# A change to a kernel

A Trainium2 kernel in raw Bass. Each change is traced through the code before it is run; then its result is given, and at the end why.

## The inputs

The reference program's inputs, by name, type and shape:

~~~text
x: float32 [8, 512, 256]
ctx_1024: float32 [8, 512, 256]
mask_BxSxS2_if1: int32 [8, 512, 512]
L0_ffn_gate_w: float32 [8, 256]
L0_ffn_gate_up_proj: float32 [8, 2048, 256]
L0_ffn_down_proj: float32 [8, 256, 1024]
L1_xattn_Wq: float32 [256, 256]
L1_xattn_bq: float32 [256]
L1_xattn_Wk: float32 [256, 256]
L1_xattn_bk: float32 [256]
L1_xattn_Wv: float32 [256, 256]
L1_xattn_bv: float32 [256]
L1_xattn_Wo: float32 [256, 256]
L1_xattn_bo: float32 [256]
L1_ffn_Wq: float32 [256, 512]
L1_ffn_Wkv: float32 [256, 1024]
L1_ffn_Ws: float32 [256, 8]
L1_ffn_Wo: float32 [8, 64, 256]
L1_ffn_bo: float32 [8, 256]
~~~

## The kernel

This version passes the check below. Parts that the changes do not touch are left out, as marked.

~~~python
from contextlib import ExitStack
import concourse.bass as bass
from concourse import mybir
ALU = mybir.AluOpType
ACT = mybir.ActivationFunctionType
AX = mybir.AxisListType
F32 = mybir.dt.float32
BF16 = mybir.dt.bfloat16
F32R = mybir.dt.float32r
I32 = mybir.dt.int32
U32 = mybir.dt.uint32
P = 128
B, S, D = 8, 512, 256
KC = D // P
TB = S // P
NT = B * TB
E, F = 8, 1024
FC = F // P
TOPK = 2
XT = 2 * P
MAXT = NT * TOPK * P // XT + E - 1
EPS = 1e-5
HEADS, DK = 16, 16
G, HG = 4, 4
SH, SDK, STOP = 8, 64, 3
# ... lines 26 to 29 left out
    def sb(self, name, shape, dt=F32):
        return self.ctx.enter_context(self.nc.sbuf_tensor(f"{self.tag}_{name}", shape, dt))
    def ps(self, name, shape, dt=F32):
        return self.ctx.enter_context(self.nc.psum_tensor(f"{self.tag}_{name}", shape, dt))
    def sem(self, name):
        self.sems.append(self.ctx.enter_context(self.nc.semaphore(f"{self.tag}_{name}")))
        return self.sems[-1]
# ... lines 37 to 66 left out
        mv = m.sb("mv", [P, NT, 2])
        std = m.sb("std", [P, NT])
        rstd = m.sb("rstd", [P, NT])
# ... lines 70 to 76 left out
        qk = m.sb("qk", [P, KC, 1])
        ex = m.sb("ex", [P, KC, S])
        at = m.sb("at", [P, 2, KC, S])
        negmax = m.sb("negmax", [P, KC * B])
# ... lines 81 to 84 left out
        wk, wv, bk = m.sb("wk", [P, KC, D]), m.sb("wv", [P, KC, D]), m.sb("bk", [P, KC])
# ... lines 86 to 134 left out
            def rest(b, c):
                pe.wait_ge(kh_ready, b * KC + c + 1)
                pe.matmul(kv[c][:, :], minus[:, :], kp[:, b % 2, 0, c, :], start=False, stop=True, skip_group_check=True).then_inc(kl_full, 1)
# ... lines 138 to 265 left out
            def add(b, par):
                dve.wait_ge(att_ready, b + 1)
                dve.tensor_tensor(x[:, bass.ds(b * TB, TB), :], att[par][:, :, :], x[:, bass.ds(b * TB, TB), :], ALU.add).then_inc(x_added, 1)
                dve.wait_ge(x_added, b + 3)
                for i in range(TB):
                    dve.bn_stats(stats[:, bass.ds(b * TB + i, 1), :], x[:, bass.ds(b * TB + i, 1), :]).then_inc(st2_done, 1)
# ... lines 272 to 290 left out
    for w, part in blocks:
        last = pool.tensor_tensor(part[:, 0, :].rearrange("p (t n) -> p t n", n=P), w.rearrange("p (t n) -> p t n", n=P),
                                  ones[:, :].rearrange("p (a n) -> p a n", a=1).to_broadcast([P, 4, P]), ALU.mult)
    last.then_inc(heads_done, 1)
    pool.wait_ge(heads_done, e + 1)
    for w, part in blocks:
        last = pool.tensor_tensor(part[:, 1, :], w, part[:, 0, :].bitcast(F32), ALU.subtract)
# ... lines 298 to 301 left out
        mv = m.sb("mv", [P, NT, 2])
        std, rstd, eps = m.sb("std", [P, NT]), m.sb("rstd", [P, NT]), m.sb("eps", [P, 1])
        zeros = m.sb("zeros", [P, 4 * D])
        gateT = m.sb("gateT", [P, KC, E])
        xt = m.sb("xt", [P, 2, KC, P])
# ... lines 307 to 328 left out
        xn_ready, xtp_ready, xt_ready, lg_ready, lg_out = (m.sem("xn_ready"), m.sem("xtp_ready"), m.sem("xt_ready"),
                                                           m.sem("lg_ready"), m.sem("lg_out"))
# ... lines 331 to 455 left out
def experts(nc, io, rows, outs, ident, ones, tile_at, bias, flag, raw, parts, w_in, heads_done, w_ready, done_sems):
    with ExitStack() as ctx:
        m = Names(nc, ctx, "ex")
        gu_p, dn_p = parts
        H = XT // P
        xin = m.sb("xin", [P, H, D])
        xp = m.sb("xp", [P, 2, KC, XT], F32R)
# ... lines 463 to 477 left out
        x_in, xtp_ready, xh_ready, xl_ready, g_ready, s_ready, u_ready, h_ready, hh_ready, hl_ready, yp_ready, y_ready, stored = (
            m.sem(n) for n in ("x_in", "xtp_ready", "xh_ready", "xl_ready", "g_ready", "s_ready", "u_ready", "h_ready",
                               "hh_ready", "hl_ready", "yp_ready", "y_ready", "stored"))
        block = ctx.enter_context(nc.Block())
        Q = FC // 2
        PIECES = B * S // P
# ... lines 484 to 545 left out
            def head():
                act.copy(xp[:, 0, :, :], xtp[:, :, :]).then_inc(xh_ready, 1)
# ... lines 548 to 584 left out
            def low(n, q):
                dve.wait_ge(hh_ready, n)
                dve.tensor_tensor(hp[:, 1, 2 * q:2 * q + 2, :], h[:, 2 * q:2 * q + 2, :], hp[:, 0, 2 * q:2 * q + 2, :].bitcast(F32),
                                  ALU.subtract).then_inc(hl_ready, 1)
# ... lines 589 to 611 left out
def cross_attention(nc, io, outs, x, weight, place, ident, ones, bias, flag, q_d, k_d, v_d, weights, w_in):
    with ExitStack() as ctx:
        m = Names(nc, ctx, "ca")
        HALF, RM = P // 2, 3 * DK
        wq, wo, bq, bv, bo = (weights[n] for n in ("wq", "wo", "bq", "bv", "bo"))
# ... lines 617 to 622 left out
        st6, mv, rstd, wk1 = m.sb("st6", [P, TB, 6]), m.sb("mv", [P, TB, 2]), m.sb("rstd", [P, TB]), m.sb("wk1", [P, 5, TB])
        xn, xT = m.sb("xn", [P, TB, D]), m.sb("xT", [P, KC, S])
# ... lines 625 to 631 left out
        negmax = m.sb("negmax", [P, 2, 2, 2, TB])
        zrow = m.sb("zrow", [2, S])
        mfull, mrow = m.sb("mfull", [HG * TB, P]), m.sb("mrow", [HG * TB, 2, P], F32R)
        pr = m.sb("pr", [P, 2, HG, S])
        vw = m.sb("vw", [P, G, TB, HG, 32])
# ... lines 637 to 640 left out
        st = [m.ps(f"st{i}", [P, S]) for i in range(2)]
        av, misc = m.ps("av", [P, S]), m.ps("misc", [P, S])
        set_up, set_late, bvb_ready = m.sem("set_up"), m.sem("set_late"), m.sem("bvb_ready")
# ... lines 644 to 651 left out
        stack_in = [m.sem(f"stack_in{g}") for g in range(G)]
        na_full, max_done, st_full, exp_done = m.sem("na_full"), m.sem("max_done"), m.sem("st_full"), m.sem("exp_done")
        mh_ready, ml_ready, m_in = m.sem("mh_ready"), m.sem("ml_ready"), m.sem("m_in")
        av_done, av_free = m.sem("av_done"), m.sem("av_free")
        rec_ready, bo_added = m.sem("rec_ready"), m.sem("bo_added")
        misc_full, misc_free = m.sem("misc_full"), m.sem("misc_free")
        block = ctx.enter_context(nc.Block())
        SETUP = 3 + 2 * G
        LOAD = 16 * 14
        SLOTS, RUNS = TB * HG, TB * HG // 2
        JOBS = [("m", 0, 0), ("n0", 0, 3), ("t0", 0, 5), ("xT0", 0, 6), ("t1", 0, 7),
                ("m", 1, 0), ("xT1", 1, 1), ("n1", 1, 3), ("o0", 1, 5), ("rv", 1, 7),
                ("m", 2, 0), ("o1", 2, 1), ("n2", 2, 3), ("q0", 2, 5),
                ("m", 3, 0), ("n3", 3, 3), ("q1", 3, 5)]
        LAST = ["n0", "t0", "t1", "o0", "o1"]
        FIRST = [("bo", 0, None), ("rv", 0, None), ("xT0", 0, None), ("xT1", 0, None), ("q0", 0, None), ("q1", 0, None), ("xT0", 1, 2), ("xT1", 1, 3),
                 ("rv", 1, 5), ("m", 0, 7), ("q0", 1, 11), ("q1", 1, 13)]
        AHEAD = 3
        nj, nf = len(JOBS), len(FIRST)
        def jobs_at(g, r):
            return [(n, j[0]) for n, j in enumerate(JOBS) if j[1:] == (g, r)]
# ... lines 673 to 677 left out
        def _(sp):
# ... lines 679 to 696 left out
            def load_q(g, b):
                for j in range(2):
                    for r in range(3):
                        lo = j * HALF + r * DK
# ... lines 701 to 746 left out
        def _(pe):
            def bank_free(n):
                if not (isinstance(n, int) and n == 0):
                    pe.wait_ge(misc_free, n)
            def max_rows(n, a, par):
                bank_free(n)
                pe.wait_ge(max_done, a * RUNS + RUNS + 2)
                pe.transpose(misc[0:HG * TB, 0:P], negmax[:, par, :, :, :].rearrange("p j i t -> p (j i t)"), ident[:, :]).then_inc(misc_full, 1)
            def output(n, c):
                bank_free(n)
                for t in range(2):
                    tok = (2 * c + t) * P
                    for i in range(KC):
                        last = pe.matmul(misc[:, t * D:(t + 1) * D], outT[:, i, tok:tok + P], wo[:, i, :], start=(i == 0), stop=(i == KC - 1))
                last.then_inc(misc_full, 1)
# ... lines 762 to 791 left out
            def score_a(g, b, s, a, masked):
# ... lines 793 to 806 left out
            def score_b(g, b, s, u, masked):
                t, i, j = s // HG, s % 2, s // 2 % 2
                rows = slice(j * HALF, (j + 1) * HALF)
                if s == 0:
                    pe.wait_ge(m_in, u * 64 + 64)
                pe.wait_ge(exp_done, u * SLOTS + s + 1)
                if masked:
                    pe.matmul(st[i][:, :], ident16[:, :], nbT[:, b % 3, t, :], start=True, stop=False)
                pe.matmul(st[i][:, :], k_stack[g][rows, i, t * P:(t + 1) * P], q_stack[g][rows, i, :],
                          start=not masked, stop=True).then_inc(st_full, 1)
# ... lines 817 to 821 left out
            def all_units(masked):
# ... lines 823 to 832 left out
                with pe.Fori(0, B) as b:
                    for g in range(G):
                        u = b * G + g
                        for r in range(RUNS):
# ... lines 837 to 849 left out
                            for n, name in jobs_at(g, r):
                                job = b * nj + (nf + n)
# ... lines 852 to 998 left out
        def _(dve):
# ... lines 1000 to 1037 left out
            def maximum(g, r, a):
                dve.wait_ge(na_full, a * RUNS + r + 1)
                dve.tensor_reduce(negmax[:, g % 2, 1 - r % 2, :, r // 2], na[r % 2][:, :, :], AX.X, ALU.max, negate=True).then_inc(max_done, 1)
# ... lines 1041 to 1128 left out
            with dve.Fori(B - AHEAD, B) as b:
                units(b, False)
            for n, name in enumerate(LAST, B * nj + nf):
# ... lines 1132 to 1138 stand in the diff
        xt = m.sb("xt", [P, KC, B * S])
        ws = m.sb("ws", [P, KC, SH])
        sig, top, topf = m.sb("sig", [P, NT, SH]), m.sb("top", [P, NT, 8]), m.sb("topf", [P, NT, 8])
        topi = m.sb("topi", [P, NT, 8], U32)
        hot = m.sb("hot", [P, STOP, NT, SH])
        kept = m.sb("kept", [P, 2, NT, SH])
# ... lines 1145 to 1150 stand in the diff
        ws_in_s, xn_ready, xtp_ready, xt_ready, lg_ready, sig_ready, step = (
            m.sem(n) for n in ("ws_in", "xn_ready", "xtp_ready", "xt_ready", "lg_ready", "sig_ready", "step"))
        gate_ready, gtp_ready, gT_ready, stored = (m.sem(n) for n in ("gate_ready", "gtp_ready", "gT_ready", "stored"))
        st6, std, eps = m.sb("st6", [P, NT, 6]), m.sb("std", [P, NT]), m.sb("eps", [P, 1])
# ... lines 1155 to 1179 stand in the diff
                pe.wait_ge(xt_ready, t + 1)
                for c in range(KC):
                    last = pe.matmul(lg[:, t, :], xt[:, c, t * P:(t + 1) * P], ws[:, c, :], start=(c == 0), stop=(c == KC - 1))
# ... lines 1183 to 1195 left out
            for b in range(B):
                if b >= 2:
                    pe.wait_ge(gT_ready, b - 1)
                for t in range(TB):
                    last = pe.transpose(gtp[b % 2][:, t * P:(t + 1) * P], gate[:, b * TB + t, :], ident[:, :])
                last.then_inc(gtp_ready, 1)
        @block.scalar
        def _(act):
# ... lines 1204 to 1209 stand in the diff
                    b = t // TB
                    act.wait_ge(stats_ready, b + 1)
                    act.activation(std[:, b * TB:(b + 1) * TB], mv[:, b * TB:(b + 1) * TB, 1], ACT.Sqrt, bias=eps[:, 0:1]).then_inc(std_ready, 1)
# ... lines 1213 to 1222 left out
        def _(dve):
# ... lines 1224 to 1263 left out
            dve.tensor_tensor(gate[:, :, :], sig[:, :, :], kept[:, 1, :, :], ALU.mult).then_inc(gate_ready, 1)
            for b in range(B):
                n_b = slice(b * S, (b + 1) * S)
                dve.wait_ge(gT_ready, b + 1)
# ... lines 1268 to 1288 stand in the diff
        rec, factor = m.sb("rec", [P, S]), m.sb("factor", [P, S])
        outT = m.sb("outT", [P, C, S])
        tick, tock = m.sb("tick", [P, 1]), m.sb("tock", [P, 1])
        na = [m.ps(f"na{i}", [P, S]) for i in range(2)]
        st = [m.ps(f"st{i}", [P, 2, S]) for i in range(2)]
        av, misc = m.ps("av", [P, S]), m.ps("misc", [P, S])
        set_up, sel_set, sel_in = m.sem("set_up"), m.sem("sel_set"), m.sem("sel_in")
        xT_in, gT_in = m.sem("xT_in"), m.sem("gT_in")
        head_ready = m.sem("head_ready")
        stack_in = [m.sem(f"stack_in{c}") for c in range(C)]
        na_full, max_done, st_full, exp_done = m.sem("na_full"), m.sem("max_done"), m.sem("st_full"), m.sem("exp_done")
        mh_ready, ml_ready = m.sem("mh_ready"), m.sem("ml_ready")
        av_done, av_free, acc_done, outT_ready = m.sem("av_done"), m.sem("av_free"), m.sem("acc_done"), m.sem("outT_ready")
        rec_ready, factor_ready = m.sem("rec_ready"), m.sem("factor_ready")
# ... lines 1303 to 1334 stand in the diff
                        sp.dma_start(dst[c][lo:lo + H, h, :].bitcast(F32), part[name][h * H:(h + 1) * H, :].bitcast(F32)).then_inc(stack_in[c], 16)
            def load_stacks(c, nq):
                sp.wait_ge(misc_free, nq + 1)
                stack(c, ((q1, 0, "qh"), (q1, H, "ql"), (q2, 0, "qh")))
                sp.dma_start(q2[c][H:H + 2, :, :].bitcast(F32), zrow[:, :].rearrange("p (a n) -> p a n", a=1).to_broadcast([2, 2, S])).then_inc(stack_in[c], 16)
                sp.wait_ge(misc_free, nq + 2)
# ... lines 1341 to 1365 stand in the diff
            sp.wait_ge(out_done, 16 * (B + 1))
            for c in range(C):
                sp.wait_ge(stack_in[c], LOAD * (B + 1 if c < 3 else B))
            sp.wait_ge(xT_in, 16 * (B + 1))
            sp.wait_ge(gT_in, 32 * B)
        @block.tensor
        def _(pe):
            def bank_free(n):
                if not (isinstance(n, int) and n == 0):
                    pe.wait_ge(misc_free, n)
            def max_rows(n, a, par, h):
# ... lines 1377 to 1400 stand in the diff
                for h in range(2):
                    last = pe.matmul(misc[h * H:(h + 1) * H, :], ones[:, 0:H], acc[:, h, :], start=True, stop=True, skip_group_check=True)
                last.then_inc(misc_full, 1)
# ... lines 1404 to 1421 stand in the diff
                    pe.wait_ge(stack_in[c], b * LOAD + LOAD)
                pe.wait_ge(max_done, a * SLOTS + (s + 1))
                pe.matmul(na[s % 2][:, :], q1[c][:, h, t * P:(t + 1) * P], k1[c][:, h, :], start=True, stop=False)
                pe.matmul(na[s % 2][:, :], q2[c][:, h, t * P:(t + 1) * P], k2[c][:, h, :], start=False, stop=True).then_inc(na_full, 1)
            def score_b(c, s, u):
                t, h = s // 2, s % 2
                if h == 0:
                    pe.wait_ge(exp_done, u * TB + (t + 1))
                out = st[t % 2][:, h, :]
                pe.matmul(out, k1[c][:, h, t * P:(t + 1) * P], q1[c][:, h, :], start=True, stop=False)
                last = pe.matmul(out, k2[c][:, h, t * P:(t + 1) * P], q2[c][:, h, :], start=False, stop=True)
                if h:
                    last.then_inc(st_full, 1)
            def values(c, t):
                for h in range(2):
                    last = pe.matmul(av[h * H:(h + 1) * H, :], vw[:, c, t, h * H:(h + 1) * H], pr[:, t, h, :],
                                     start=(t == 0), stop=(t == TB - 1), skip_group_check=True)
                last.then_inc(av_done, 1)
# ... lines 1440 to 1446 stand in the diff
                for s in range(SLOTS):
                    score_a(a, 0, s, a)
# ... lines 1449 to 1491 stand in the diff
                act.wait_ge(misc_full, n + 1)
# ... lines 1493 to 1501 stand in the diff
                act.copy(sumS[:, :], misc[:, :]).then_inc(misc_free, 1)
            def take(u):
                act.wait_ge(av_done, u * TB + 4)
                act.wait_ge(outT_ready, u + 1)
                act.copy(avs[:, :], av[:, :]).then_inc(av_free, 1)
            def m_out(n, c, h):
                act.wait_ge(misc_full, n + 1)
# ... lines 1509 to 1544 stand in the diff
        def _(pool):
# ... lines 1546 to 1552 stand in the diff
            pool.wait_ge(sel_set, 1)
            pool.affine_select(out=sel[:, :], in_=sel[:, :], compare_op=ALU.is_ge, fill=0.0,
                               base=0, pattern=[[1, SH * H]], channel_multiplier=-H).then_inc(sel_set, 1)
            pool.wait_ge(sel_set, 2)
            pool.affine_select(out=sel[:, :], in_=sel[:, :], compare_op=ALU.is_ge, fill=0.0,
                               base=H - 1, pattern=[[-1, SH * H]], channel_multiplier=H).then_inc(sel_set, 1)
            def gated(c, u):
# ... lines 1560 to 1568 stand in the diff
                    for t in (2, 3):
                        pool.wait_ge(exp_done, u * TB + (t + 3))
                        pool.wait_ge(acc_done, u * 3 + (t + 2))
                        pool.tensor_tensor(acc[:, :, :], acc[:, :, :], pr[:, t, :, :], ALU.add).then_inc(acc_done, 1)
                        if t == 2:
                            gated((g - 1) % C, u)
            gated(C - 1, B * C)
        @block.vector
        def _(dve):
# ... lines 1578 to 1589 stand in the diff
            def reciprocal(n, u, i):
                dve.wait_ge(misc_free, n + 1)
                half = slice(i * S // 2, (i + 1) * S // 2)
                dve.reciprocal(rec[:, half], sumS[:, half]).then_inc(rec_ready, 1)
            def gate(n, u):
                dve.wait_ge(misc_full, n + 1)
                dve.wait_ge(rec_ready, u * 2 + 4)
                dve.wait_ge(outT_ready, u + 1)
                dve.tensor_tensor(factor[:, :], misc[:, :], rec[:, :], ALU.mult).then_inc(factor_ready, 1)
                dve.wait_ge(factor_ready, u + 1)
                dve.memset(tick[:, :], 0.0).then_inc(misc_free, 1)
            def add(n, i, b):
                dve.wait_ge(misc_full, n + 1)
                t = b * TB + 2 * i
                tiles = x[:, t:t + 2, :] if isinstance(b, int) else x[:, bass.ds(t, 2), :]
                dve.tensor_tensor(tiles, misc[:, :].rearrange("p (t n) -> p t n", t=2), tiles, ALU.add).then_inc(misc_free, 1)
            for c in range(C):
                dve.memset(k2[c][H:P, :, :].bitcast(F32), 1.0).then_inc(set_up, 1)
                dve.memset(q2[c][H:P, :, :].bitcast(F32), 0.0).then_inc(set_up, 1)
# ... lines 1609 to 1614 stand in the diff
                dve.memset(rec[:, i:i + 1], 0.0).then_inc(rec_ready, 1)
            dve.wait_ge(max_done, 2)
            dve.wait_ge(exp_done, 2)
# ... lines 1618 to 1644 stand in the diff
            for i in range(2):
                add(last_job(f"o{i}"), i, B - 1)
            dve.wait_ge(misc_free, last_job("o1") + 1)
def build(nc, io):
    with ExitStack() as ctx:
        m = Names(nc, ctx, "all")
        ident, before, ones = m.sb("ident", [P, P]), m.sb("before", [P, P]), m.sb("ones", [P, P])
        iota8 = m.sb("iota8", [P, E])
        x = m.sb("x", [P, NT, D])
        stats = m.sb("stats", [P, NT, 6])
        mv, rstd = m.sb("mv", [P, NT, 2]), m.sb("rstd", [P, NT])
# ... lines 1656 to 1659 left out
        rows = nc.dram_tensor("expert_rows", ((MAXT + 1) * XT, D), F32).ap()
        outs = nc.dram_tensor("expert_outs", (MAXT * XT, D), F32).ap()
        bias = nc.dram_tensor("mask_bias", (2 * B * S, S), BF16).ap()
# ... lines 1663 to 1670 stand in the diff
            w = Names(nc, c2, "moe")
            raw = (w.sb("gu_raw", [P, KC, 2 * F]), w.sb("dn_raw", [P, FC, D]))
            parts = ([w.sb(f"gu_p{i}", [P, 2, KC, 2 * F], F32R) for i in range(2)],
                     [w.sb(f"dn_p{i}", [P, 2, FC, D], F32R) for i in range(2)])
            w_in, heads_done, w_ready = w.sem("w_in"), w.sem("heads_done"), w.sem("w_ready")
# ... lines 1676 to 1678 left out
            experts(nc, io, rows, outs, ident, ones, tile_at, bias, flag, raw, parts, w_in, heads_done, w_ready, done_sems)
        with ExitStack() as c2:
            w = Names(nc, c2, "cross")
            weights = {"wq": w.sb("wq", [P, KC, D]), "wo": w.sb("wo", [P, KC, D]), "bq": w.sb("bq", [P, KC]), "bv": w.sb("bv", [P, KC]), "bo": w.sb("bo", [P, D])}
# ... lines 1683 to 1693 stand in the diff
    return {
        "x": f(np.reshape(a["x"], (B * S, D))),
# ... lines 1696 to 1709 left out
def kernel(**inputs):
# ... lines 1711 to 1715 left out
    io = {name: nc.dram_tensor(name, v.shape, mybir.dt.from_np(v.dtype), kind="ExternalInput").ap() for name, v in arrays.items()}
    io["out"] = nc.dram_tensor("out", (B * S, D), F32, kind="ExternalOutput").ap()
# ... lines 1718 to 1720 left out
~~~

## The check

Each version is built for the chip and then run in the instruction-level simulator with its race detector on. The run must end, and the outputs must be finite and agree with the reference within bounds. A version can fail by a data race, a semaphore race, a deadlock, NaN or inf, wrong values, a read of memory that it has not written, or a refusal by the build. The simulator fills memory that was never written with NaN and refuses most reads of bytes that still belong to an earlier tile.

## Change 1, to the kernel above

~~~diff
--- before.py
+++ after.py
@@ -1132,7 +1132,7 @@
                 if name[0] != "t":
                     evacuate(n, name, None, B * G + 1, B - 1, B + 1)
             dve.wait_ge(misc_free, B * nj + nf + len(LAST))
-def self_gates(nc, io, x, mv, rstd, ident, iota8, xT_d, gT_d, weights):
+def self_gates(nc, io, x, mv, rstd, ident, iota8, xT_d, gT_d, weights, wo, bo3):
     with ExitStack() as ctx:
         m = Names(nc, ctx, "sg")
         xn = m.sb("xn", [P, 4, D])
@@ -1145,6 +1145,9 @@
         gate = m.sb("gate", [P, NT, SH])
         gT = m.sb("gT", [SH, B * S])
         gh, gl = m.sb("gh", [SH, B * S], F32R), m.sb("gl", [SH, B * S], F32R)
+        raw = {n: m.sb("raw_" + n, [P, KC, SH * SDK]) for n in weights}
+        bo, boh, bol = m.sb("bo", [SH, D]), m.sb("boh", [SH, D], F32R), m.sb("bol", [SH, D], F32R)
+        xp = m.sb("xp", [P, 2, 2, KC, S], F32R)
         xtp = [m.ps(f"xtp{i}", [P, KC, P]) for i in range(2)]
         lg = m.ps("lg", [P, NT, SH])
         gtp = [m.ps(f"gtp{i}", [SH, S]) for i in range(2)]
@@ -1155,25 +1158,46 @@
         st_ready, stats_ready, std_ready, rstd_ready, eps_set, w_in = (
             m.sem(n) for n in ("st_ready", "stats_ready", "std_ready", "rstd_ready", "eps_set", "w_in"))
         gh_ready, gl_ready = m.sem("gh_ready"), m.sem("gl_ready")
+        xh_ready, xl_ready, wh_ready, wl_ready, bo_put = (m.sem(n) for n in ("xh_ready", "xl_ready", "wh_ready", "wl_ready", "bo_put"))
+        x_put = [m.sem(f"x_put{i}") for i in range(2)]
         block = ctx.enter_context(nc.Block())
         @block.gpsimd
         def _(pool):
-            for w, name in weights[:-1]:
-                pool.dma_start(w[:, :, :], io[name].rearrange("(c p) n -> p c n", p=P)).then_inc(w_in, 16)
-            w, name = weights[-1]
-            pool.dma_start(w[:, :], io[name]).then_inc(w_in, 16)
-            pool.wait_ge(w_in, 16 * len(weights))
+            for n in weights:
+                pool.dma_start(raw[n][:, :, :], io[n].rearrange("(c p) n -> p c n", p=P)).then_inc(w_in, 16)
+            pool.dma_start(bo[:, :], io["sbo"]).then_inc(w_in, 16)
+            pool.dma_start(wo[:, :, :], io["sWo"].rearrange("(c p) n -> p c n", p=P)).then_inc(w_in, 16)
+            pool.memset(bo3[:, :].bitcast(F32), 0.0).then_inc(wl_ready, 1)
+            def low(b):
+                pool.wait_ge(xh_ready, b + 1)
+                pool.tensor_tensor(xp[:, b % 2, 1, :, :], xt[:, :, b * S:(b + 1) * S], xp[:, b % 2, 0, :, :].bitcast(F32), ALU.subtract).then_inc(xl_ready, 1)
+            for b in range(2):
+                low(b)
+            for i, n in enumerate(weights):
+                pool.wait_ge(wh_ready, i + 1)
+                pool.tensor_tensor(weights[n][:, 1, :, :], raw[n][:, :, :], weights[n][:, 0, :, :].bitcast(F32), ALU.subtract).then_inc(wl_ready, 1)
+                low(b + 1 + i)
+            pool.wait_ge(wh_ready, 4)
+            pool.tensor_tensor(bol[:, :], bo[:, :], boh[:, :].bitcast(F32), ALU.subtract).then_inc(wl_ready, 1)
+            for b in range(5, B):
+                low(b)
+            pool.wait_ge(w_in, 16 * 5)
         @block.sync
         def _(sp):
             sp.dma_start(ws[:, :, :], io["sWs"].rearrange("(c p) e -> p c e", p=P)).then_inc(ws_in_s, 16)
             for b in range(B):
-                sp.wait_ge(xt_ready, (b + 1) * TB)
-                sp.dma_start(xT_d.rearrange("(c p) n -> p c n", p=P)[:, :, b * S:(b + 1) * S], xt[:, :, b * S:(b + 1) * S]).then_inc(stored, 16)
+                sp.wait_ge(xl_ready, b + 1)
+                sp.dma_start(xT_d.rearrange("(r c p) n -> p r c n", r=2, p=P)[:, :, :, b * S:(b + 1) * S], xp[:, b % 2, :, :, :].bitcast(F32)).then_inc(x_put[b % 2], 16)
+            sp.wait_ge(wl_ready, 5)
+            for lo, part in ((0, boh), (SH, boh), (2 * SH, bol)):
+                sp.dma_start(bo3[lo:lo + SH, :].bitcast(F32), part[:, :].bitcast(F32)).then_inc(bo_put, 16)
             sp.wait_ge(gl_ready, B)
-            sp.dma_start(gT_d[0:SH, :], gT[:, :]).then_inc(stored, 16)
-            sp.dma_start(gT_d[SH:2 * SH, :], gh[:, :].bitcast(F32)).then_inc(stored, 16)
-            sp.dma_start(gT_d[2 * SH:3 * SH, :], gl[:, :].bitcast(F32)).then_inc(stored, 16)
-            sp.wait_ge(stored, 16 * (B + 3))
+            sp.dma_start(gT_d[0:SH, :], gh[:, :].bitcast(F32)).then_inc(stored, 16)
+            sp.dma_start(gT_d[SH:2 * SH, :], gl[:, :].bitcast(F32)).then_inc(stored, 16)
+            sp.wait_ge(stored, 16 * 2)
+            sp.wait_ge(bo_put, 16 * 3)
+            for i in range(2):
+                sp.wait_ge(x_put[i], 16 * (B // 2))
         @block.tensor
         def _(pe):
             def gate_tile(t):
@@ -1204,6 +1228,17 @@
             def copy_out(t):
                 act.wait_ge(xtp_ready, t + 1)
                 act.copy(xt[:, :, t * P:(t + 1) * P], xtp[t % 2][:, :, :]).then_inc(xt_ready, 1)
+                if t % TB == TB - 1:
+                    b = t // TB
+                    act.wait_ge(xt_ready, t + 1)
+                    if b >= 2:
+                        act.wait_ge(x_put[b % 2], 16 * (b // 2))
+                    act.copy(xp[:, b % 2, 0, :, :], xt[:, :, b * S:(b + 1) * S]).then_inc(xh_ready, 1)
+                    if b == 1:
+                        act.wait_ge(w_in, 16 * 5)
+                        for n in weights:
+                            act.copy(weights[n][:, 0, :, :], raw[n][:, :, :]).then_inc(wh_ready, 1)
+                        act.copy(boh[:, :], bo[:, :]).then_inc(wh_ready, 1)
             act.wait_ge(eps_set, 1)
             for t in range(NT):
                 if t % TB == 0:
@@ -1268,21 +1303,22 @@
                 dve.tensor_copy(gh[:, n_b], gT[:, n_b]).then_inc(gh_ready, 1)
                 dve.wait_ge(gh_ready, b + 1)
                 dve.tensor_tensor(gl[:, n_b], gT[:, n_b], gh[:, n_b].bitcast(F32), ALU.subtract).then_inc(gl_ready, 1)
-def self_attention(nc, io, x, ident, ones, xT_d, gT_d, wq, wk, wv, wo, bo):
+def self_attention(nc, io, x, ident, ones, xT_d, gT_d, weights, wo, bo3):
     with ExitStack() as ctx:
         m = Names(nc, ctx, "sa")
         C = SH // 2
         H = SDK
         sel = m.sb("sel", [SH, SH * H])
-        sel2 = m.sb("sel2", [2 * SH, SH * H], F32R)
-        gparts = m.sb("gparts", [2 * SH, S], F32R)
-        xT, gT = m.sb("xT", [P, KC, S]), m.sb("gT", [SH, S])
+        sel2 = m.sb("sel2", [P, SH * H], F32R)
+        gparts = m.sb("gparts", [P, S], F32R)
+        identr = m.sb("identr", [P, P], F32R)
+        xT = m.sb("xT", [P, 2, KC, S], F32R)
         part = {n: m.sb(n, [P, S], F32R) for n in ("qh", "ql", "kh", "kl")}
         q1, q2, k1, k2 = ([m.sb(f"{n}_{c}", [P, 2, S], F32R) for c in range(C)] for n in ("q1", "q2", "k1", "k2"))
         zrow = m.sb("zrow", [2, S])
         vw = m.sb("vw", [P, C, TB, P])
         negmax = m.sb("negmax", [P, 2, 2, TB])
-        parts = m.sb("parts", [P, 2, 2, TB, 2])
+        parts = m.sb("parts", [P, 2, 2, TB, P], F32R)
         pr = m.sb("pr", [P, TB, 2, S])
         acc = m.sb("acc", [P, 2, S])
         avs, sumS = m.sb("avs", [P, S]), m.sb("sumS", [P, S])
@@ -1303,32 +1339,30 @@
         misc_full, misc_free = m.sem("misc_full"), m.sem("misc_free")
         out_done = m.sem("out_done")
         block = ctx.enter_context(nc.Block())
-        SETUP = 5 + 3 * C
+        SETUP = 6 + 3 * C
         out = io["out"].rearrange("(t p) d -> p t d", p=P)
         SLOTS = 2 * TB
         LOAD = 16 * 13
         JOBS = []
         for g in range(C):
-            if g == 1:
-                JOBS += [("q", g, 0, 1), ("k", g, 1, 1), ("sum", g, 2, 1), ("o0", g, 2, 1), ("v", g, 3, 1), ("o1", g, 4, 1)]
-            else:
-                JOBS += [("q", g, 0, 1), ("k", g, 1, 1), ("sum", g, 2, 1), ("v", g, 3, 1)]
-            JOBS += [("m0", g, 4, 1), ("m1", g, 5, 1), ("gate", g, 6, 1)]
-        FIRST = ["q", "k", "v"] * 3 + ["m0", "m1"]
+            JOBS += {0: [("q", 0, 0), ("k", 0, 2), ("v2a", 0, 4), ("sum", 0, 5), ("v2b", 0, 6), ("m0", 0, 7), ("m1", 0, 9), ("gate", 0, 10)],
+                     1: [("q", 1, 0), ("k", 1, 2), ("o0", 1, 4), ("sum", 1, 5), ("o1", 1, 6), ("m0", 1, 7), ("m1", 1, 9), ("gate", 1, 10)],
+                     2: [("q", 2, 0), ("k", 2, 2), ("v0a", 2, 4), ("sum", 2, 5), ("m0", 2, 6), ("m1", 2, 7), ("gate", 2, 9)],
+                     3: [("q", 3, 0), ("k", 3, 2), ("v0b", 3, 4), ("sum", 3, 5), ("m0", 3, 6), ("m1", 3, 7), ("gate", 3, 9)]}[g]
+        FIRST = ["q", "k"] * 3 + ["v0a", "v0b", "m0", "m1"]
         LAST = ["sum", "gate", "o0", "o1"]
+        TERMS = ((0, 0), (0, 1), (1, 0))
         nj, nf = len(JOBS), len(FIRST)
         def job(b, g, name):
             return b * nj + (nf + next(n for n, j in enumerate(JOBS) if j[0] == name and j[1] == g))
-        def jobs_at(g, s):
-            return [j[0] for j in JOBS if j[1:3] == (g, s)]
-        def pieces_at(g, s):
-            return [(j[0], s - j[2] + j[3] - 1, j[3]) for j in JOBS if j[1] == g and 0 <= j[2] - s < j[3]]
+        def jobs_at(g, p):
+            return [j[0] for j in JOBS if j[1:] == (g, p)]
         def last_job(name):
             return B * nj + nf + LAST.index(name)
         @block.sync
         def _(sp):
             def load_x(n):
-                sp.dma_start(xT[:, :, :], xT_d.rearrange("(c p) n -> p c n", p=P)[:, :, bass.ds(n, S)]).then_inc(xT_in, 16)
+                sp.dma_start(xT[:, :, :, :].bitcast(F32), xT_d.rearrange("(r c p) n -> p r c n", r=2, p=P)[:, :, :, bass.ds(n, S)]).then_inc(xT_in, 16)
             def stack(c, pairs):
                 for dst, lo, name in pairs:
                     for h in range(2):
@@ -1341,25 +1375,25 @@
                 stack(c, ((k1, 0, "kh"), (k1, H, "kh"), (k2, 0, "kl")))
             load_x(0)
             sp.wait_ge(sel_set, 3)
+            sp.wait_ge(set_up, SETUP)
             for i in range(2):
                 sp.dma_start(sel2[i * SH:(i + 1) * SH, :].bitcast(F32), sel[:, :]).then_inc(sel_in, 16)
-            sp.wait_ge(set_up, SETUP)
             for c in range(3):
-                load_stacks(c, 3 * c)
+                load_stacks(c, 2 * c)
             with sp.Fori(0, B) as b:
                 for g in range(C):
                     u = b * C + g
                     load_stacks((g + 3) % C, job(b, g, "q"))
                     if g == 0:
                         after = sp.snap(((b + 1) % B) * S)
-                        sp.wait_ge(misc_full, job(b, g, "v") + 1)
+                        sp.wait_ge(misc_full, job(b, g, "v2b") + 1)
                         load_x(after)
                     if g == 2:
                         sp.dma_start(out[:, bass.ds(((b + (B - 1)) % B) * TB, TB), :], x[:, bass.ds(((b + (B - 1)) % B) * TB, TB), :]).then_inc(out_done, 16)
                     if g == 1:
                         sp.wait_ge(misc_full, job(b, g, "o1") + 1)
-                        sp.dma_start(gT[:, :], gT_d[0:SH, bass.ds(b * S, S)]).then_inc(gT_in, 16)
-                        sp.dma_start(gparts[:, :].bitcast(F32), gT_d[SH:3 * SH, bass.ds(b * S, S)]).then_inc(gT_in, 16)
+                        sp.dma_start(gparts[0:2 * SH, :].bitcast(F32), gT_d[0:2 * SH, bass.ds(b * S, S)]).then_inc(gT_in, 16)
+                        sp.dma_start(gparts[2 * SH:3 * SH, :].bitcast(F32), gT_d[0:SH, bass.ds(b * S, S)]).then_inc(gT_in, 16)
             sp.wait_ge(misc_free, last_job("o1") + 1)
             sp.wait_ge(out_done, 16 * B)
             sp.dma_start(out[:, (B - 1) * TB:, :], x[:, (B - 1) * TB:, :]).then_inc(out_done, 16)
@@ -1377,24 +1411,27 @@
                 bank_free(n)
                 pe.wait_ge(ml_ready, a * 2 + (h + 1))
                 for t in range(TB):
-                    last = pe.matmul(misc[H:H + 2, t * P:(t + 1) * P], parts[:, par, h, t, :], ident[:, :], start=True, stop=True)
+                    last = pe.matmul(misc[:, t * P:(t + 1) * P], parts[:, par, h, t, :], identr[:, :], start=True, stop=True)
                 last.then_inc(misc_full, 1)
-            def project(n, name, c, b, piece=0, count=1):
-                if piece == 0:
-                    bank_free(n)
+            def project(n, name, c, b):
+                bank_free(n)
+                if name[0] == "v":
+                    c0, lo = int(name[1]), "ab".index(name[2]) * 2
+                    for t in range(2):
+                        tok = (lo + t) * P
+                        for i in range(KC):
+                            for wr, xr in TERMS:
+                                last = pe.matmul(misc[:, t * D:(t + 1) * D], xT[:, xr, i, tok:tok + P], weights["sWv"][:, wr, i, c0 * P:(c0 + 2) * P],
+                                                 start=(i == 0 and (wr, xr) == TERMS[0]), stop=(i == KC - 1 and (wr, xr) == TERMS[-1]))
+                else:
                     if name == "q":
                         pe.wait_ge(xT_in, b * 16 + 16)
-                if name == "v":
-                    for t in range(piece * TB // count, (piece + 1) * TB // count):
-                        for i in range(KC):
-                            last = pe.matmul(misc[:, t * P:(t + 1) * P], xT[:, i, t * P:(t + 1) * P], wv[:, i, c * P:(c + 1) * P],
-                                             start=(i == 0), stop=(i == KC - 1))
-                else:
-                    w = wq if name == "q" else wk
-                    for i in range(piece * KC // count, (piece + 1) * KC // count):
-                        last = pe.matmul(misc[:, :], w[:, i, c * P:(c + 1) * P], xT[:, i, :], start=(i == 0), stop=(i == KC - 1))
-                if piece == count - 1:
-                    last.then_inc(misc_full, 1)
+                    w = weights["sWq" if name == "q" else "sWk"]
+                    for i in range(KC):
+                        for wr, xr in TERMS:
+                            last = pe.matmul(misc[:, :], w[:, wr, i, c * P:(c + 1) * P], xT[:, xr, i, :],
+                                             start=(i == 0 and (wr, xr) == TERMS[0]), stop=(i == KC - 1 and (wr, xr) == TERMS[-1]))
+                last.then_inc(misc_full, 1)
             def sums(n, u):
                 bank_free(n)
                 pe.wait_ge(acc_done, u * 3 + 3)
@@ -1404,18 +1441,16 @@
             def gates(n, c):
                 bank_free(n)
                 pe.matmul(misc[:, :], sel2[:, c * P:(c + 1) * P], gparts[:, :], start=True, stop=True).then_inc(misc_full, 1)
-            def output(n, b, i, pieces):
-                if 0 in pieces:
-                    bank_free(n)
-                    pe.wait_ge(outT_ready, b * C + 2)
-                for t in pieces:
+            def output(n, b, i):
+                bank_free(n)
+                pe.wait_ge(outT_ready, b * C + 2)
+                for t in range(2):
                     tok = (2 * i + t) * P
                     out = misc[:, t * D:(t + 1) * D]
                     for c in range(C):
                         pe.matmul(out, outT[:, c, tok:tok + P], wo[:, c, :], start=(c == 0), stop=False)
-                    last = pe.matmul(out, gT[:, tok:tok + P], bo[:, :], start=False, stop=True)
-                if 1 in pieces:
-                    last.then_inc(misc_full, 1)
+                    last = pe.matmul(out, gparts[:, tok:tok + P], bo3[:, :], start=False, stop=True)
+                last.then_inc(misc_full, 1)
             def score_a(c, b, s, a):
                 h, t = s // TB, s % TB
                 if s == 0:
@@ -1440,7 +1475,7 @@
             pe.wait_ge(set_up, SETUP)
             pe.wait_ge(sel_in, 32)
             for n, name in enumerate(FIRST[:-2]):
-                project(n, name, n // 3, 0)
+                project(n, name, n // 2, 0)
             for t in range(TB - 1):
                 values(C - 1, t)
             for a in range(2):
@@ -1449,43 +1484,50 @@
                 if a == 0:
                     for h in range(2):
                         max_rows(nf - 2 + h, 0, 0, h)
+            def jobs(g, p, b):
+                u = b * C + g
+                for name in jobs_at(g, p):
+                    n = job(b, g, name)
+                    if name[0] == "m":
+                        max_rows(n, u + 1, (g + 1) % 2, int(name[1]))
+                    elif name == "sum":
+                        sums(n, u)
+                    elif name == "gate":
+                        if g == 1:
+                            pe.wait_ge(gT_in, b * 32 + 32)
+                        gates(n, (g - 1) % C)
+                    elif name[0] == "o":
+                        output(n, b, int(name[1]))
+                    else:
+                        project(n, name, (g + 3) % C, b if g == 0 else b + 1)
             with pe.Fori(0, B) as b:
                 for g in range(C):
                     u = b * C + g
-                    for s in range(SLOTS):
-                        if s == 0:
+                    for r in range(TB):
+                        if r == 0:
                             pe.wait_ge(misc_free, b * nj + (nf if g == 0 else nf + next(n for n, j in enumerate(JOBS) if j[:2] == ("m1", g - 1)) + 1))
-                        score_b(g, s, u)
-                        score_a((g + 2) % C, b if g < 2 else b + 1, s, u + 2)
-                        if s == 1:
+                        for s in (2 * r, 2 * r + 1):
+                            score_b(g, s, u)
+                        jobs(g, 3 * r, b)
+                        for s in (2 * r, 2 * r + 1):
+                            score_a((g + 2) % C, b if g < 2 else b + 1, s, u + 2)
+                        jobs(g, 3 * r + 1, b)
+                        if r == 0:
                             pe.wait_ge(exp_done, u * TB + 2)
                             values((g - 1) % C, TB - 1)
-                        if s >= 3 and s % 2:
-                            t = s // 2 - 1
+                        else:
+                            t = r - 1
                             pe.wait_ge(exp_done, u * TB + (t + 3))
                             if t == 0:
                                 pe.wait_ge(av_free, u + 1)
                             values(g, t)
-                        for name, piece, count in pieces_at(g, s):
-                            n = job(b, g, name)
-                            if name[0] == "m":
-                                max_rows(n, u + 1, (g + 1) % 2, int(name[1]))
-                            elif name == "sum":
-                                sums(n, u)
-                            elif name == "gate":
-                                if g == 1:
-                                    pe.wait_ge(gT_in, b * 32 + 32)
-                                gates(n, (g - 1) % C)
-                            elif name[0] == "o":
-                                output(n, b, int(name[1]), (0, 1) if count == 1 else (piece,))
-                            else:
-                                project(n, name, (g + 3) % C, b if g == 0 else b + 1, piece, count)
+                        jobs(g, 3 * r + 2, b)
             pe.wait_ge(exp_done, B * C * TB + 2)
             values(C - 1, TB - 1)
             sums(last_job("sum"), B * C)
             gates(last_job("gate"), C - 1)
             for i in range(2):
-                output(last_job(f"o{i}"), B, i, (0, 1))
+                output(last_job(f"o{i}"), B, i)
         @block.scalar
         def _(act):
             def head(n, name, k, prev):
@@ -1493,9 +1535,11 @@
                 if prev is not None:
                     act.wait_ge(*prev)
                 act.copy(part[name + "h"][:, :], misc[:, :]).then_inc(head_ready, 1)
-            def v_out(n, c):
+            def v_out(n, name):
+                c0, lo = int(name[1]), "ab".index(name[2]) * 2
                 act.wait_ge(misc_full, n + 1)
-                act.copy(vw[:, c, :, :], misc[:, :].rearrange("p (t n) -> p t n", n=P)).then_inc(misc_free, 1)
+                act.copy(vw[:, c0:c0 + 2, lo:lo + 2, :].rearrange("p c t n -> p t c n"),
+                         misc[:, :].rearrange("p (t c n) -> p t c n", t=2, n=P)).then_inc(misc_free, 1)
             def sum_out(n, u):
                 act.wait_ge(misc_full, n + 1)
                 act.wait_ge(rec_ready, u * 2 + 2)
@@ -1509,36 +1553,38 @@
                 act.copy(q2[c][H:H + 2, h, :], misc[H:H + 2, :]).then_inc(misc_free, 1)
             act.wait_ge(set_up, SETUP)
             for n, name in enumerate(FIRST[:-2]):
-                c = n // 3
-                if name == "v":
-                    v_out(n, c)
+                c = n // 2
+                if name[0] == "v":
+                    v_out(n, name)
                 else:
                     head(n, name, None, (stack_in[c - 1], LOAD) if c else None)
             for h in range(2):
                 m_out(nf - 2 + h, 0, h)
             act.activation(tock[:, :], ident[:, 0:1], ACT.Exp)
+            def jobs(g, p, b):
+                for name in jobs_at(g, p):
+                    n = job(b, g, name)
+                    if name == "sum":
+                        sum_out(n, b * C + g)
+                    elif name in "qk":
+                        head(n, name, None, (stack_in[(g + 2) % C], b * LOAD + (2 * LOAD if g >= 2 else LOAD)))
+                    elif name[0] == "v":
+                        v_out(n, name)
+                    elif name[0] == "m":
+                        m_out(n, (g + 1) % C, int(name[1]))
             with act.Fori(0, B) as b:
                 for g in range(C):
                     u = b * C + g
-                    for s in range(SLOTS):
-                        if s % 2:
-                            t = s // 2
-                            act.wait_ge(st_full, u * TB + (t + 1))
-                            act.wait_ge(av_done, u * TB + (t + 1))
-                            act.wait_ge(acc_done, u * 3 + max(t, 1))
-                            act.activation(pr[:, t, :, :], st[t % 2][:, :, :], ACT.Exp, scale=H ** -0.5).then_inc(exp_done, 1)
-                        if s == 2:
+                    for r in range(TB):
+                        act.wait_ge(st_full, u * TB + (r + 1))
+                        act.wait_ge(av_done, u * TB + (r + 1))
+                        act.wait_ge(acc_done, u * 3 + max(r, 1))
+                        act.activation(pr[:, r, :, :], st[r % 2][:, :, :], ACT.Exp, scale=H ** -0.5).then_inc(exp_done, 1)
+                        jobs(g, 3 * r, b)
+                        jobs(g, 3 * r + 1, b)
+                        if r == 0:
                             take(u)
-                        for name in jobs_at(g, s):
-                            n = job(b, g, name)
-                            if name == "sum":
-                                sum_out(n, u)
-                            elif name in "qk":
-                                head(n, name, None, (stack_in[(g + 2) % C], b * LOAD + (2 * LOAD if g >= 2 else LOAD)))
-                            elif name == "v":
-                                v_out(n, (g + 3) % C)
-                            elif name[0] == "m":
-                                m_out(n, (g + 1) % C, int(name[1]))
+                        jobs(g, 3 * r + 2, b)
             take(B * C)
             sum_out(last_job("sum"), B * C)
         @block.gpsimd
@@ -1546,7 +1592,8 @@
             pool.memset(pr[:, :, :, :], 1.0).then_inc(set_up, 1)
             pool.memset(vw[:, :, :, :], 0.0).then_inc(set_up, 1)
             pool.memset(outT[:, :, :], 0.0).then_inc(outT_ready, 1)
-            pool.memset(gT[:, :], 0.0).then_inc(set_up, 1)
+            pool.memset(parts[:, :, :, :, :].bitcast(F32), 0.0).then_inc(set_up, 1)
+            pool.memset(sel2[:, :].bitcast(F32), 0.0).then_inc(set_up, 1)
             for i in range(3):
                 pool.memset(acc[:, :, i * P:(i + 1) * P] if i < 2 else acc[:, :, 2 * P:S], 1.0).then_inc(acc_done, 1)
             pool.memset(sel[:, :], 1.0).then_inc(sel_set, 1)
@@ -1560,9 +1607,19 @@
                 pool.wait_ge(factor_ready, u + 1)
                 pool.wait_ge(av_free, u + 1)
                 pool.tensor_tensor(outT[:, c, :], avs[:, :], factor[:, :], ALU.mult).then_inc(outT_ready, 1)
+            def split_max(a, par, h):
+                pool.wait_ge(max_done, a * SLOTS + (h * TB + TB + 2))
+                pool.tensor_tensor(parts[:, par, h, :, H], negmax[:, par, h, :], ones[:, 0:TB], ALU.mult).then_inc(mh_ready, 1)
+                pool.wait_ge(mh_ready, a * 2 + (h + 1))
+                pool.tensor_tensor(parts[:, par, h, :, H + 1], negmax[:, par, h, :], parts[:, par, h, :, H].bitcast(F32), ALU.subtract).then_inc(ml_ready, 1)
+            pool.wait_ge(set_up, SETUP)
+            for h in range(2):
+                split_max(0, 0, h)
             with pool.Fori(0, B) as b:
                 for g in range(C):
                     u = b * C + g
+                    for h in range(2):
+                        split_max(u + 1, (g + 1) % 2, h)
                     pool.wait_ge(misc_full, job(b, g, "sum") + 1)
                     pool.wait_ge(exp_done, u * TB + 4)
                     pool.tensor_tensor(acc[:, :, :], pr[:, 0, :, :], pr[:, 1, :, :], ALU.add).then_inc(acc_done, 1)
@@ -1578,12 +1635,9 @@
             def maximum(par, s, a):
                 dve.wait_ge(na_full, a * SLOTS + (s + 1))
                 h, t = s // TB, s % TB
+                if h == 0 and t == 0 and not (isinstance(a, int) and a < 2):
+                    dve.wait_ge(ml_ready, a * 2 - 2)
                 dve.tensor_reduce(negmax[:, par, h, t:t + 1], na[s % 2][:, :], AX.X, ALU.max, negate=True).then_inc(max_done, 1)
-                if t == TB - 1:
-                    dve.wait_ge(max_done, a * SLOTS + (s + 3))
-                    dve.tensor_copy(parts[:, par, h, :, 0].bitcast(F32R), negmax[:, par, h, :]).then_inc(mh_ready, 1)
-                    dve.wait_ge(mh_ready, a * 2 + (h + 1))
-                    dve.tensor_tensor(parts[:, par, h, :, 1].bitcast(F32R), negmax[:, par, h, :], parts[:, par, h, :, 0], ALU.subtract).then_inc(ml_ready, 1)
             def rest(n, name, k):
                 dve.wait_ge(head_ready, k + 1)
                 dve.tensor_tensor(part[name + "l"][:, :], misc[:, :], part[name + "h"][:, :].bitcast(F32), ALU.subtract).then_inc(misc_free, 1)
@@ -1609,6 +1663,7 @@
                 dve.memset(q1[c][H:P, 0, 0:1].bitcast(F32), 0.0).then_inc(set_up, 1)
             dve.memset(zrow[:, :], 0.0).then_inc(set_up, 1)
             dve.memset(gparts[:, :].bitcast(F32), 0.0).then_inc(set_up, 1)
+            dve.tensor_copy(identr[:, :], ident[:, :]).then_inc(set_up, 1)
             for i in range(2):
                 dve.memset(negmax[:, i, 0, 0:1], 0.0).then_inc(max_done, 1)
                 dve.memset(factor[:, i:i + 1], 0.0).then_inc(exp_done, 1)
@@ -1618,27 +1673,33 @@
             dve.wait_ge(rec_ready, 2)
             k = 0
             for n, name in enumerate(FIRST[:-2]):
-                if name != "v":
+                if name in "qk":
                     rest(n, name, k)
                     k += 1
             for a in range(2):
                 for s in range(SLOTS):
                     maximum(a, s, a)
+            def jobs(g, p, b):
+                u = b * C + g
+                for name in jobs_at(g, p):
+                    n = job(b, g, name)
+                    if name in "qk":
+                        rest(n, name, u * 2 + (6 + "qk".index(name)))
+                    elif name == "gate":
+                        gate(n, u)
+                    elif name[0] == "o":
+                        add(n, int(name[1]), (b + (B - 1)) % B)
             with dve.Fori(0, B) as b:
                 for g in range(C):
                     u = b * C + g
-                    for s in range(SLOTS):
-                        maximum(g % 2, s, u + 2)
-                        if s in (3, 4):
-                            reciprocal(job(b, g, "sum"), u, s - 3)
-                        for name in jobs_at(g, s):
-                            n = job(b, g, name)
-                            if name in "qk":
-                                rest(n, name, u * 2 + (6 + "qk".index(name)))
-                            elif name == "gate":
-                                gate(n, u)
-                            elif name[0] == "o":
-                                add(n, int(name[1]), (b + (B - 1)) % B)
+                    for r in range(TB):
+                        jobs(g, 3 * r, b)
+                        for s in (2 * r, 2 * r + 1):
+                            maximum(g % 2, s, u + 2)
+                            if r == 2:
+                                reciprocal(job(b, g, "sum"), u, s - 2 * r)
+                        jobs(g, 3 * r + 1, b)
+                        jobs(g, 3 * r + 2, b)
             for i in range(2):
                 reciprocal(last_job("sum"), B * C, i)
             gate(last_job("gate"), B * C)
@@ -1663,8 +1724,8 @@
         q_d = nc.dram_tensor("cross_q", ((B + 2) * 2 * D, S), F32).ap()
         k_d = nc.dram_tensor("cross_k", (B * 2 * D, S), F32).ap()
         v_d = nc.dram_tensor("cross_v", (B * P, G * TB * HG * 32), F32).ap()
-        xT_d = nc.dram_tensor("normed_T", (D, B * S), F32).ap()
-        gT_d = nc.dram_tensor("gates_T", (3 * SH, B * S), F32).ap()
+        xT_d = nc.dram_tensor("normed_T", (2 * D, B * S), F32).ap()
+        gT_d = nc.dram_tensor("gates_T", (2 * SH, B * S), F32).ap()
         done_sems = constants(nc, ident, before, ones, iota8)
         done_sems += feature_attention(nc, io, io["x"], io["ctxT"], x, stats, ident, k_d, v_d)
         with ExitStack() as c2:
@@ -1683,11 +1744,10 @@
             cross_attention(nc, io, outs, x, weight, place, ident, ones, bias, flag, q_d, k_d, v_d, weights, w.sem("w_in"))
         with ExitStack() as c2:
             w = Names(nc, c2, "self")
-            wq, wk, wv = (w.sb(n, [P, KC, SH * SDK]) for n in ("wq", "wk", "wv"))
-            wo, bo = w.sb("wo", [P, SH * SDK // P, D]), w.sb("bo", [SH, D])
-            self_gates(nc, io, x, mv, rstd, ident, iota8, xT_d, gT_d,
-                       ((wq, "sWq"), (wk, "sWk"), (wv, "sWv"), (wo, "sWo"), (bo, "sbo")))
-            self_attention(nc, io, x, ident, ones, xT_d, gT_d, wq, wk, wv, wo, bo)
+            weights = {n: w.sb(n, [P, 2, KC, SH * SDK], F32R) for n in ("sWq", "sWk", "sWv")}
+            wo, bo3 = w.sb("wo", [P, SH * SDK // P, D]), w.sb("bo3", [P, D], F32R)
+            self_gates(nc, io, x, mv, rstd, ident, iota8, xT_d, gT_d, weights, wo, bo3)
+            self_attention(nc, io, x, ident, ones, xT_d, gT_d, weights, wo, bo3)
 def layout(a):
     import numpy as np
     f = lambda v: np.ascontiguousarray(v)
~~~

### Trace

1. Hunks in the diff's order.
 - `self_gates` signature and buffers: `raw` (three tensors), `bo`, `boh`, `bol`, `xp`; semaphores `xh_ready`, `xl_ready`, `wh_ready`, `wl_ready`, `bo_put`, `x_put[2]`.
 - `self_gates` gpsimd and sync bodies: loads into `raw`, `bo`, `wo`; `low(b)`; weight low parts; stores of `xp` to `xT_d`, of `boh`/`bol` into `bo3`, of `gh`/`gl` to `gT_d`.
 - `copy_out` on scalar: makes the high parts of x, the weights and `bo`.
 - `self_attention` buffers: `sel2`, `gparts` on 128 partitions, `identr`, `xT` in two parts, `parts` widened to P columns, `gT` dropped.
 - `SETUP`, `JOBS`, `FIRST`, `TERMS`; loads; `project`, `output`, `max_rows`; loop shape on four engines; `split_max` moved to Pool.
 - `build`: `xT_d` and `gT_d` shapes; `weights` as three [P, 2, KC, 512] F32R tensors, `bo3` on 128 partitions.

2. Who writes `xp` before it is stored? Scalar writes part 0 after `act.wait_ge(xt_ready, t + 1)`, then `xh_ready`. Pool's `low(b)` waits `xh_ready >= b + 1` and writes part 1. Sync waits `xl_ready >= b + 1`, which implies both.
 - Slot reuse: for b = 2, scalar waits `x_put[0] >= 16`, the completion of store 0. For b = 7 it waits `x_put[1] >= 48`, stores 1, 3 and 5.
 - Pool's write to part 1 follows through `xh_ready`. The slot reuse closes.

3. Can Pool and scalar lock each other? Pool runs `low(0)`, `low(1)`, then waits `wh_ready >= 1`. Scalar does the weight copies right after the b = 1 head, after `w_in >= 80`.
 - Five loads were issued by Pool before any wait: three weights, `bo`, `wo`, which gives 80.
 - Then `low(b + 1 + i)` uses b = 1 left by the loop: `low(2)`, `low(3)`, `low(4)`; the last loop does 5, 6, 7. All eight batches are covered once.
 - Scalar at b = 2 needs store 0, which needs `low(0)`. No cycle.

4. Is `bo3` zeroed before the DMAs into it? `wl_ready` gets 1 (memset), 3 (weights) and 1 (`bol`), total 5, and sync waits for 5. `boh` is read under the same wait: `wh_ready >= 4` was met by Pool before `bol`. Rows 0 to 63, 64 to 127... here SH is 8, so the rows are 0 to 7, 8 to 15 and 16 to 23; the memset covers the rest. Closed.
 - This also fixes the sizes: SH = 8, SDK = 64, SH * SDK = 512.

5. Does the enlarged `self_gates` fit in SBUF? First a sum that takes SH as 8, NT = 8 * 4 = 32, KC = 2, S = 512, B * S = 4096. The Trainium skill's SBUF page gives 224 KiB per partition, about 208 KiB usable after the DMA scratch; tensors of fewer partitions reserve their bytes on all 128.
 - Outer: `x` 32 * 256 * 4 = 32768; `ident`, `before`, `ones` 1536; `stats` 768; `mv` and `rstd` 384; `iota8` 32. Sum 35488.
 - Weights: three of 2 * 2 * 512 * 4 = 8192, 24576; `wo` 4096; `bo3` 1024. Sum 29696.
 - Gates, old: `xn` 4096; `xt` 2 * 4096 * 4 = 32768; `ws` 64; `ws` is exactly 2 * 8 * 4 = 64; `sig` 32 * 8 * 4 = 1024; `top`, `topf`, `topi` 3072; `hot` 3072; `kept` 2048; `gate` 1024; `gT`, `gh`, `gl` 16384 each, 49152; `st6` 768; `std` and `eps` 132. Sum 97220.
 - Gates, new: `raw` three of 2 * 512 * 4 = 4096, 12288; `bo`, `boh`, `bol` 3072; `xp` 2 * 2 * 2 * 512 * 4 = 16384. Sum 31744.
 - Total 194148 bytes, about 190 KiB, plus unseen small tensors. It is below 208 KiB = 212992 by about 18 KiB. The space fear closes here.
 - `self_attention`: the outer 35488 and weights 29696, with `sel`, `sel2`, `gparts`, `zrow` 8192; `identr` 512; `xT` 8192; four `part` 8192; sixteen stacks 65536; `vw` 8192; `negmax` 64; `parts` 8192; `pr` 16384; `acc`, `avs`, `sumS`, `rec`, `factor` 12288; `outT` 8192; `tick`, `tock` 8. Total 209128, which is about 3,700 under about 212,800. Lines 1656 to 1659 are left out and may add to it, so this is narrow but not shown to fail.

6. Do the gate rows match? `gparts` rows 0 to 7 hold gh, 8 to 15 gl, 16 to 23 gh; `sel2` is one in the first two groups and zero below, giving gh + gl. `bo3` has boh, boh, bol, giving the three product terms. Rows 24 up are zeroed on both sides. The values close.

7. Do the max rows land right? `split_max` writes columns H = 64 and 65 of `parts`; the matmul with `identr` puts them on rows 64 and 65 of `misc`, which `m_out` reads as `misc[H:H + 2, :]`. `split_max(0, 0, h)` waits `max_done >= 6` and 10: the two seeds plus four and eight maxima. Closed.
 - Reuse of `negmax`: for a = 2, `maximum` waits `ml_ready >= 2`, both halves of a = 0. Closed.

8. Does `SETUP` still equal the number of increments of `set_up`? Passing code: Pool `pr`, `vw`, `gT` make 3; Vector makes 3 per c (`k2`, `q2`, `q1`), 12, and `zrow`, `gparts`, 2. Total 17, and `SETUP = 5 + 3 * C` is 17.
 - Changed code, Pool: `pr`, `vw`, `parts` and `sel2`, 4. The `gT` line gave way to two lines.
 - Changed code, Vector: 12, `zrow`, `gparts`, and the added `dve.tensor_copy(identr[:, :], ident[:, :]).then_inc(set_up, 1)`, 15.
 - Total 19, while `SETUP = 6 + 3 * C` is 18. Two net increments were added and the constant rose by one.

9. What does the short count do? `wait_ge(set_up, 18)` on sync, tensor, scalar and now Pool passes one increment early. Two engines feed it with no order between them: for tensor and scalar, 4 from Pool and 14 from Vector meets it, and so does 3 from Pool and 15 from Vector. Nothing says which.
 - In the first case the missing one is the `identr` copy, read by `max_rows`. In the second it is the `sel2` memset, which sync's DMA into `sel2` and `gates` depend on.
 - Could another wait cover them? Sync also waits `sel_set >= 3`, and those Pool instructions stand after the `sel2` memset. For tensor, `sel_in >= 32` follows the sync DMA. For `identr`, `max_rows` waits `ml_ready`, which depends on `max_done`; those maxima come after the copy on Vector's queue.
 - Still, for tensor and scalar the wait at 18 is ambiguous on any schedule, and the nineteenth increment is unordered with it.

10. Remaining places. `v_out` splits `misc` as t, c, n, matching `project`'s `t * D` columns over chunks c0 and c0 + 1. `load_x(after)` waits on "v2b", the last reader of batch b's `xT` in JOBS. The stack counts `load_stacks(c, 2 * c)` match FIRST's q, k pairs. Nothing earlier fails there.

11. Forecast: the `self_gates` rework, the layouts and the space close, the space narrowly. The fault met first is `set_up`: 19 increments from two unordered engines against a wait for 18. It is a wait that different increments can meet, certain on every schedule. An unordered access to `identr` or `sel2` is its possible consequence and ranks second, and a build refusal over unseen tensors third.

Verdict before the run: it fails with a semaphore race (chance of passing: 4 in 100).

### Result

The version failed with a semaphore race.

~~~text
SemaphoreRace: Activation (I-9787) waits for semaphore $249 sa_set_up >= 18, which can be met by Pool (I-10117) (incremented it to 1), Pool (I-10118) (incremented it to 2), DVE (I-10355) (incremented it to 3), DVE (I-10356) (incremented it to 4), Pool (I-10120) (incremented it to 5), DVE (I-10357) (incremented it to 6), Pool (I-10121) (incremented it to 7), DVE (I-10358) (incremented it to 8), DVE (I-10359) (incremented it to 9), DVE (I-10360) (incremented it to 10), DVE (I-10361) (incremented it to 11), DVE (I-10362) (incremented it to 12), DVE (I-10363) (incremented it to 13), DVE (I-10364) (incremented it to 14), DVE (I-10365) (incremented it to 15), DVE (I-10366) (incremented it to 16), DVE (I-10367) (incremented it to 17), DVE (I-10368) (incremented it to 18) and also by Pool (I-10117) (incremented it to 1), Pool (I-10118) (incremented it to 2), DVE (I-10355) (incremented it to 3), 
~~~

## Trying a fix

Steps 8 and 9 already found this: the Activation wait `sa_set_up >= 18` is `act.wait_ge(set_up, SETUP)`. The first listed set is Pool's four increments plus DVE's first fourteen, I-10355 to I-10368; the second set is cut off. `SETUP` must count all nineteen.

~~~diff
--- before.py
+++ after.py
@@ -1340,5 +1340,5 @@
         out_done = m.sem("out_done")
         block = ctx.enter_context(nc.Block())
-        SETUP = 6 + 3 * C
+        SETUP = 7 + 3 * C
         out = io["out"].rearrange("(t p) d -> p t d", p=P)
         SLOTS = 2 * TB
~~~

With C = 4 the constant becomes 19, equal to four Pool and fifteen Vector increments, so every wait needs all of them and none is left over. Both engines issue theirs before their own wait on `set_up`, so no deadlock arises. Space is unchanged. The main risk is a second fault that this one hid, in the new job order, the `parts` handover or the values; the printed counts of those close. Chance of passing: 80 in 100.

The patched version passed the check.

The pass confirms the count of 19; the patched version was not run on a chip. The patch cures the fault and gives up nothing of the change: each wait on `set_up` now needs every setup increment. The forecast's "Both engines issue theirs before their own wait on `set_up`" is false for Vector: its printed lines hold no such wait, only Pool's do. No other printed place needs mending.

## Why change 1 failed

A wait for at least a count is sound only if one set of increments can meet it, or if the increments left out are ordered after it or after those it counted. The message reports a breach of that rule: two sets of increments can meet the same wait. The passing kernel kept it by counting every increment of `set_up`.

Harm on a chip is unclear (not run). The wait may pass before `identr` or `sel2` is written, but other waits stand before their use: `ml_ready` for `identr`, and `sel_set` and `sel_in` for `sel2`. The printed material does not fully settle whether these suffice.

The trace in hindsight. The forecast was right, and step 8 decided it. Step 1 is false at "loop shape on four engines": three loops were reshaped, tensor, scalar and vector; Pool's only gained `split_max`. Step 4's "Rows 0 to 63, 64 to 127" is wrong, and its own sentence corrects it to 0 to 7, 8 to 15 and 16 to 23. Step 6 is inexact at "`sel2` is one in the first two groups": each group is a copy of `sel`, whose two `affine_select` calls keep ones only in the 64 columns of each row's own head; its sum gh + gl still holds. Step 5's sums recount correctly (194148 and 209128); it left open whether left-out lines exceed the remaining about 3,700 bytes, and the patched version, which differs only in `SETUP`, settles that space doubt for the build.

To carry over. When a change adds or replaces instructions that increment a setup semaphore fed by two engines, recount every increment against the constant that the waits use; a constant below the total can let different increments meet the wait, unless those left out are ordered after the wait or after those it counted.
